# A change to a kernel

A Trainium2 kernel in Tile for eight cores. Each change is traced through the code before it is run; then its result is given, and at the end why.

## The inputs

From the reference program:

~~~python
kernel_name = 'mk_cond_seq_d2_seqx_r2_52c14e'
~~~

The reference program's inputs, by name, type and shape, before any split over the cores:

~~~text
x: bfloat16 [8, 512, 512]
cond_1024: bfloat16 [8, 512]
L0_cond_g1: bfloat16 [512]
L0_cond_w_ada1: bfloat16 [1024, 512]
L0_cond_b_ada1: bfloat16 [1024]
L0_cond_w_qkv: bfloat16 [1536, 512]
L0_cond_b_qkv: bfloat16 [1536]
L0_cond_w_proj: bfloat16 [512, 512]
L0_cond_b_proj: bfloat16 [512]
L0_cond_g2: bfloat16 [512]
L0_cond_w_ada2: bfloat16 [1024, 512]
L0_cond_b_ada2: bfloat16 [1024]
L0_cond_w_fc1: bfloat16 [2048, 512]
L0_cond_b_fc1: bfloat16 [2048]
L0_cond_w_fc2: bfloat16 [512, 2048]
L0_cond_b_fc2: bfloat16 [512]
L1_cond_norm1_w: bfloat16 [512]
L1_cond_film1_w: bfloat16 [512, 1024]
L1_cond_film1_b: bfloat16 [1024]
L1_cond_q_w: bfloat16 [512, 512]
L1_cond_q_b: bfloat16 [512]
L1_cond_k_w: bfloat16 [512, 512]
L1_cond_k_b: bfloat16 [512]
L1_cond_v_w: bfloat16 [512, 512]
L1_cond_v_b: bfloat16 [512]
L1_cond_proj_w: bfloat16 [512, 512]
L1_cond_proj_b: bfloat16 [512]
L1_cond_norm2_w: bfloat16 [512]
L1_cond_film2_w: bfloat16 [512, 1024]
L1_cond_film2_b: bfloat16 [1024]
L1_cond_mlp_w1: bfloat16 [512, 2048]
L1_cond_mlp_b1: bfloat16 [2048]
L1_cond_mlp_w2: bfloat16 [2048, 512]
L1_cond_mlp_b2: bfloat16 [512]
~~~

## The kernel

This version passes the check below. Parts that the changes do not touch are left out, as marked.

~~~python
from contextlib import ExitStack
from concourse import mybir
import concourse.bass as bass
from concourse.libnrt import PhysicalAddress, get_dma_mask_from_physical, logical_to_physical_core_id
from concourse.kernels.custom_comms.operand import DstId, remote_transfer
AF = mybir.ActivationFunctionType
ALU = mybir.AluOpType
AX = mybir.AxisListType
BF = mybir.dt.bfloat16
F16 = mybir.dt.float16
F32 = mybir.dt.float32
I16 = mybir.dt.int16
ALL8 = ("core_a", "core_b", "hbm")
AB = ("core_a", "core_b")
GROUPS = [list(range(8))]
def input_shard_spec():
    return {
        "x": (ALL8, None, None),
        "L0_cond_w_ada1": (ALL8, None),
        "L0_cond_b_ada1": (ALL8,),
        "L0_cond_w_ada2": (ALL8, None),
        "L0_cond_b_ada2": (ALL8,),
# ... lines 23 to 36 left out
def kernel(tc, ins, outs):
    nc = tc.nc
    out = outs[0]
    V, S, G, T = nc.vector, nc.scalar, nc.gpsimd, nc.tensor
    ET = mybir.EngineType
    L0 = lambda n: ins["L0_cond_" + n]
    L1 = lambda n: ins["L1_cond_" + n]
    with ExitStack() as es:
# ... lines 45 to 50 left out
        gp = es.enter_context(tc.psum_pool(name="gp", bufs=2))
        att = ExitStack()
        ap_ = att.enter_context(tc.psum_pool(name="ap", bufs=2))
        op_ = att.enter_context(tc.psum_pool(name="op", bufs=1))
# ... lines 55 to 58 left out
        def gps(dt=F32, n=512):
            return gp.tile([128, n], dt, name="g", tag="g")
        def load(eng, pool, shape, nm, ap):
            t = pool.tile(shape, BF, name=nm)
            eng.dma_start(out=t[:], in_=ap)
            return t
# ... lines 65 to 72 left out
        def brow(nm, ap):
            return load(nc.sync, cp, [128, 512], nm, ap.partition_broadcast(128))
        def after(dma, inst):
            tc.add_manual_dep(dma.ins, inst.ins.name,
                              mybir.DependencyInfo(mybir.DependencyClass.Sync, mybir.DependencyReason.DATA),
                              reason="keep bulk loads behind a small exchange")
        idb = cp.tile([128, 128], BF, name="idb")
        idf = cp.tile([128, 128], F32, name="idf")
        idh = cp.tile([128, 128], F16, name="idh")
        onf = cp.tile([128, 128], F32, name="onf")
        onbb = cp.tile([128, 128], BF, name="onbb")
# ... lines 84 to 91 left out
        cnt = cp.tile([1, 6], F32, name="cnt")
        for i, n in enumerate((1024 * 512, 1536 * 512, 1024 * 512, 512 * 512, 2048 * 512, 2048 * 512)):
            V.memset(cnt[:, i:i + 1], 1.0 / n)
        mhalf = cp.tile([128, 4], F32, name="mhalf")
        V.memset(mhalf[:], -0.5)
        m1536 = cp.tile([128, 1], F32, name="m1536")
        V.memset(m1536[:], -1536.0)
        p1536 = cp.tile([128, 1], F32, name="p1536")
        V.memset(p1536[:], 1536.0)
        selz = cp.tile([128, 4, 32], BF, name="selz")
# ... lines 102 to 104 left out
        bmask = cp.tile([128, 32], BF, name="bmask")
# ... lines 106 to 108 left out
        def rstd_of(ss, n):
            ms = sp.tile([128, 4], F32, name="ms", tag="ms")
            G.tensor_scalar(out=ms[:, :n], in0=ss, scalar1=1e-6, scalar2=None, op0=ALU.add)
            rs = sp.tile([128, 4], F32, name="rstd", tag="rstd")
            G.tensor_tensor(out=rs[:, :n], in0=ms[:, :n], in1=mhalf[:, :n], op=ALU.pow)
            return rs
        def transpose4(src, dst, eng, pool=None):
            ps = (pool or gps)(BF)
            for k in range(4):
                T.transpose(ps[:, 128 * k:128 * k + 128], src[:, 128 * k:128 * k + 128], idb[:])
            v = ps[:].rearrange("p (k c) -> p k c", c=128)
            if eng is S:
                S.activation(dst, v, AF.Copy)
            else:
                V.tensor_copy(dst, v)
        x1a = cp.tile([1, 8, 2], F32, name="x1a")
        x1b = cp.tile([1, 8, 4], F32, name="x1b")
        e1r = st.tile([1, 8, 128], BF, name="e1r")
        e2r = cp.tile([1, 8, 640], BF, name="e2r")
        w1_ = wp.tile([128, 8192], BF, name="w1", tag="w1")
        qkvT = w1_[:, 0:6144].rearrange("p (r f) -> p r f", r=8)
        projT = w1_[:, 6144:8192].rearrange("p (r f) -> p r f", r=8)
        fc1T = wp.tile([128, 8, 1024], BF, name="fc1T", tag="w2")
        fc2T = wp.tile([128, 8, 1024], BF, name="fc2T", tag="w3")
        aw = wp.tile([128, 8, 520], BF, name="aw")
        xdT = rp.tile([128, 4, 512], BF, name="xdT", tag="b")
        turn = [0]
        ring = [(ap_, "sc"), (op_, "po"), (ap_, "sc"), (op_, "pz")]
        def sps(dt=F32, n=512):
            turn[0] += 1
            pool, tag = ring[turn[0] % len(ring)]
            return pool.tile([128, n], dt, name="sps", tag=tag)
# ... lines 141 to 146 left out
        with ss_:
            def share(dst, src, i, acq, **kw):
                kw = kw or dict(repeat="R p f -> S p R f")
                inc = cc.remote_dma_broadcast_einops(dst, src, remote_sem=cc.sems[i], **kw)
                cc.wait_inc(cc.sems[i], inc, acquire=[acq])
            junk = st.tile([128, 1024], BF, name="junk")
            acc = st.tile([128, 2], F32, name="acc")
            accb = st.tile([128, 4], F32, name="accb")
            def sums(a, c0, n, dst, i):
                ps = sps()
                T.matmul(ps[0:1, 0:n], onf[:, 0:1], a[:, 0:n], start=True, stop=True)
                x = st.tile([1, 4], F32, name="x1s%d" % i)
                r = V.tensor_tensor(out=x[:, 0:n], in0=ps[0:1, 0:n], in1=cnt[:, c0:c0 + n], op=ALU.mult)
                share(dst[:], x[:, 0:n], i, dst[:])
                return r
            V.tensor_reduce(out=acc[:, 0:1], in_=wa1[:], axis=AX.X, op=ALU.add, apply_absolute_value=True)
            S.activation(junk[:, 0:768], wqkv[:], AF.Abs, accum_out=acc[:, 1:2])
            cm = st.tile([8, 4], F32, name="cm")
# ... lines 165 to 168 left out
            xt = rp.tile([128, 4, 512], BF, name="xt")
# ... lines 170 to 178 left out
            wpj = s2.tile([128, 4, 256], BF, name="wpj")
# ... lines 180 to 182 left out
            stg = cp.tile([56, 128], BF, name="stg")
# ... lines 184 to 197 left out
            cqh = st.tile([8, 512], F16, name="cqh")
            cq = st.tile([8, 512], BF, name="cq")
            V.tensor_scalar(out=cqh[:], in0=cc_[:], scalar1=cm[:, 2:3], scalar2=1536.0, op0=ALU.mult, op1=ALU.add)
            V.tensor_scalar(out=cq[:], in0=cqh[:], scalar1=1536.0, scalar2=cm[:, 1:2], op0=ALU.subtract, op1=ALU.mult)
            cT = s2.tile([128, 2, 4, 8], BF, name="cT")
# ... lines 203 to 212 left out
            def scales(xr, n, nm):
                ps = sps()
                T.matmul(ps[:, 0:8 * n], onf[0:1, :], xr[:].rearrange("p r f -> p (r f)"), start=True, stop=True)
                isw = cp.tile([128, n], F32, name="isw" + nm)
                sw = cp.tile([128, n], F32, name="sw" + nm)
                V.tensor_reduce(out=isw[:], in_=ps[:, 0:8 * n].rearrange("p (r f) -> p f r", r=8), axis=AX.X,
                                op=ALU.add)
                V.tensor_scalar(out=isw[:], in0=isw[:], scalar1=1e-5, scalar2=None, op0=ALU.max)
                V.reciprocal(sw[:], isw[:])
                return isw, sw
            def tern(w, sc, n, nm, pool=st):
                y = pool.tile([128, n], F16, name="y" + nm)
                V.tensor_scalar(out=y[:], in0=w[:], scalar1=sc, scalar2=1536.0, op0=ALU.mult, op1=ALU.add)
                V.tensor_scalar(out=y[:], in0=y[:], scalar1=1537.0, scalar2=1535.0, op0=ALU.min, op1=ALU.max)
                return y
            def tpost(y, nb):
                ps = sps(F16, 1024)
                for j in range(nb):
                    T.transpose(ps[:, 128 * j:128 * j + 128], y[:, 128 * j:128 * j + 128], idh[:])
                return ps
            def tpevac(ps, nb, dst, eng):
                v = ps[:, 0:128 * nb].rearrange("p (j c) -> p j c", c=128)
                if eng is V:
                    V.tensor_scalar(out=dst, in0=v, scalar1=1536.0, scalar2=None, op0=ALU.subtract)
                else:
                    S.activation(dst, v, AF.Identity, bias=m1536[:, 0:1])
            ssx = st.tile([128, 4], F32, name="ssx")
# ... lines 240 to 242 left out
            xn = rp.tile([128, 4, 512], BF, name="xn", tag="a")
# ... lines 244 to 246 left out
            a1T = st.tile([128, 4, 128], BF, name="a1T")
# ... lines 248 to 253 left out
            e1 = st.tile([8, 128], BF, name="e1")
# ... lines 255 to 257 left out
            qkvS = st.tile([128, 768], BF, name="qkvS")
# ... lines 259 to 265 left out
            def tpb(srcs, nm):
                ps = sps(BF, 1024)
                for j, s in enumerate(srcs):
                    T.transpose(ps[:, 128 * j:128 * j + 128], s, idb[:])
                r = s2.tile([128, 128 * len(srcs)], BF, name=nm)
                S.activation(r[:], ps[:, 0:128 * len(srcs)], AF.Copy)
                return r
# ... lines 273 to 279 left out
            vec = cp.tile([128, 56], F32, name="vec")
            vqb = cp.tile([128, 8], BF, name="vqb")
            projS = st.tile([128, 256], BF, name="projS")
# ... lines 283 to 286 left out
            vrep = s2.tile([128, 4, 8], BF, name="vrep")
            V.tensor_copy(vrep[:], vqb[:, 4:8].unsqueeze(2).to_broadcast([128, 4, 8]))
            pe2 = ap_.tile([128, 1024], F32, name="pe2", tag="sc")
            paw = ap_.tile([128, 1024], F32, name="paw", tag="sc")
# ... lines 291 to 294 left out
            def modrows(er, gb, nm, pool, eng):
                ps = pool()
                T.matmul(ps[:], onb[0:1, :], er[:, 0:4, 0:128], start=True, stop=True)
                a = cp.tile([128, 512], BF, name="modA" + nm)
# ... lines 299 to 301 left out
                b = cp.tile([128, 512], BF, name="modB" + nm)
# ... lines 303 to 308 left out
            xm = [wk_.tile([128, 512], BF, name="xm", tag="xm", bufs=4) for _ in range(4)]
            mq = [sp.tile([128, 3, 2], F32, name="mq", tag="mq") for _ in range(2)]
            ym = [None] * 4
            def mul_a(t, E=V):
                E.tensor_tensor(out=xm[t][:], in0=xn[:, t], in1=A1[:], op=ALU.mult)
            def add_b(t, E=V):
                E.tensor_tensor(out=xm[t][:], in0=xm[t][:], in1=B1[:], op=ALU.add)
# ... lines 316 to 327 left out
            a2T = s2.tile([128, 4, 128], BF, name="a2T")
# ... lines 329 to 338 left out
            e2 = s2.tile([8, 640], BF, name="e2")
            e2f = s2.tile([8, 640], F32, name="e2f")
            aws = s2.tile([128, 520], BF, name="aws")
# ... lines 342 to 352 left out
            def amax(t):
                V.tensor_reduce(out=mq[t // 2][:, 0, t % 2:t % 2 + 1], in_=xm[t][:], axis=AX.X, op=ALU.max,
                                apply_absolute_value=True)
            def step(p):
                V.tensor_scalar(out=mq[p][:, 1], in0=mq[p][:, 0], scalar1=1e-5, scalar2=1.0 / 127, op0=ALU.max,
                                op1=ALU.mult)
            def inv(p):
                V.reciprocal(mq[p][:, 2], mq[p][:, 1])
            def qy(t, E):
                ym[t] = wk_.tile([128, 512], F16, name="qy", tag="qy", bufs=3)
                s_ = mq[t // 2][:, 2, t % 2:t % 2 + 1]
                if E is S:
                    S.activation(ym[t][:], xm[t][:], AF.Identity, scale=s_, bias=p1536[:, 0:1])
                else:
                    V.tensor_scalar(out=ym[t][:], in0=xm[t][:], scalar1=s_, scalar2=1536.0, op0=ALU.mult, op1=ALU.add)
            xqs = [None] * 4
            def finq(t):
                xq = xqs[t] = wk_.tile([128, 512], BF, name="xq", tag="xq", bufs=3)
                V.tensor_scalar(out=xq[:], in0=ym[t][:], scalar1=1536.0, scalar2=mq[t // 2][:, 1, t % 2:t % 2 + 1],
                                op0=ALU.subtract, op1=ALU.mult)
            def fint(t, eng):
                transpose4(xqs[t][:], xdT[:, :, 128 * t:128 * t + 128], eng)
# ... lines 375 to 391 left out
            WQ = qkvT.rearrange("p (k h) c -> p k (h c)", h=2)
            WP = projT.rearrange("p (k h) c -> p k (h c)", h=2)
            qT = rp.tile([128, 4, 512], BF, name="qT", tag="c")
            kT = rp.tile([128, 4, 512], BF, name="kT", tag="d")
            vv = rp.tile([128, 4, 512], BF, name="vv", tag="e")
            isa = lambda i: iswa[:, i:i + 1]
            isb = lambda i: iswb[:, i:i + 1]
            def proj_q(g, hf):
                tk = slice(256 * hf, 256 * hf + 256)
                ps = gps(n=256)
                for k in range(4):
                    T.matmul(ps[:], WQ[:, k, 128 * g:128 * g + 128], xdT[:, k, tk], start=(k == 0), stop=(k == 3))
                V.tensor_scalar(out=qT[:, g, tk], in0=ps[:], scalar1=isa(1), scalar2=col("bqk", g), op0=ALU.mult,
                                op1=ALU.add)
            def proj_k(g, c=slice(0, 512)):
                ps = gps(n=c.stop - c.start)
                for k in range(4):
                    T.matmul(ps[:], WQ[:, k, 512 + 128 * g:640 + 128 * g], xdT[:, k, c], start=(k == 0), stop=(k == 3))
                V.tensor_scalar(out=kT[:, g, c], in0=ps[:], scalar1=isa(1), scalar2=col("bqk", 4 + g), op0=ALU.mult,
                                op1=ALU.add)
            def proj_v(t, ps):
                for k in range(4):
                    T.matmul(ps[:], xdT[:, k, 128 * t:128 * t + 128], WQ[:, k, 1024:1536], start=(k == 0),
                             stop=(k == 3))
            def evac_v(t, ps):
                V.scalar_tensor_tensor(out=vv[:, t], in0=ps[:], scalar=isa(1), in1=bvb[:], op0=ALU.mult, op1=ALU.add)
            col = lambda nm, i: vec[:, rows[nm] + i:rows[nm] + i + 1]
            vps = [op_.tile([128, 512], F32, name="vps", tag=tg) for tg in ("po", "pz")]
# ... lines 420 to 427 left out
        def values2(t):
            ps = vps[1] if t == 1 else gps()
            proj_v(t, ps)
            evac_v(t, ps)
        yf1 = [s2.tile([128, 1024], F16, name="yf1")]
        yf2 = s2.tile([128, 1024], F16, name="yf2")
        G.tensor_scalar(out=yf1[0][:], in0=wf1[:], scalar1=swb[:, 2:3], scalar2=1536.0, op0=ALU.mult, op1=ALU.add)
        G.tensor_scalar(out=yf1[0][:], in0=yf1[0][:], scalar1=1535.0, scalar2=1537.0, op0=ALU.max, op1=ALU.min)
        def tern_fc2():
            G.tensor_scalar(out=yf2[:], in0=wf2[:], scalar1=swb[:, 3:4], scalar2=1536.0, op0=ALU.mult, op1=ALU.add)
            G.tensor_scalar(out=yf2[:], in0=yf2[:], scalar1=1535.0, scalar2=1537.0, op0=ALU.max, op1=ALU.min)
        fc1S = s2.tile([128, 1024], BF, name="fc1S")
        def share_fc1():
            ps = gps(F16, 1024)
            for j in range(8):
                T.transpose(ps[:, 128 * j:128 * j + 128], yf1[0][:, 128 * j:128 * j + 128], idh[:])
            tpevac(ps, 8, fc1S[:].rearrange("p (c j) -> p j c", j=8), V)
            share(fc1T[:], fc1S[:], 6, fc1T[:])
        def share_fc2():
            fc2S = s2.tile([128, 2, 512], BF, name="fc2S")
            ps = gps(F16, 1024)
            for j in range(8):
                T.transpose(ps[:, 128 * j:128 * j + 128], yf2[:, 128 * j:128 * j + 128], idh[:])
            tpevac(ps, 8, fc2S[:].rearrange("p k (c j) -> p j k c", j=4), V)
            share(fc2T[:], fc2S[:].rearrange("p k f -> p (k f)"), 8, fc2T[:])
        e2b = cp.tile([128, 8, 128], BF, name="e2b")
        bvp = cp.tile([128, 512], BF, name="bvp")
        A2 = cp.tile([128, 512], BF, name="modA2")
        B2 = e2b[:, 4:8].rearrange("p r c -> p (r c)")
        ucol = cp.tile([128, 4], F32, name="ucol")
        fcol = [cp.tile([128, 8], F32, name="fcol%d" % i) for i in range(2)]
        e2d = nc.dram_tensor("e2d", [8, 640], BF, kind="Internal").ap()
# ... lines 460 to 462 left out
        def second_rows():
            ps = gps()
            for i in range(2):
                for r in range(8):
                    T.matmul(ps[:, 8 * i + r:8 * i + r + 1], e2r[:, r, 128 + 128 * i:256 + 128 * i], onb[0:1, 0:1],
                             start=True, stop=True)
            yield
            for i, nm in ((0, "n1"), (1, "n2")):
                f = fcol[i]
                V.scalar_tensor_tensor(out=f[:, 0:4], in0=ps[:, 8 * i:8 * i + 4], scalar=1.0,
                                       in1=vec[:, rows[nm]:rows[nm] + 4], op0=ALU.add, op1=ALU.mult)
                V.tensor_copy(f[:, 4:8], ps[:, 8 * i + 4:8 * i + 8])
            yield
            V.scalar_tensor_tensor(out=A2[:], in0=e2b[:, 0:4].rearrange("p r c -> p (r c)"), scalar=1.0, in1=g2b[:],
                                   op0=ALU.add, op1=ALU.mult)
            V.tensor_copy(ucol[:].rearrange("p (h t) -> p h t", h=2), aw[:, 0:2, 256:258])
        late = {}
        def keep_warm(n):
            ps = gps()
            for _ in range(n):
                T.matmul(ps[:], idb[:], bvb[:], start=True, stop=True)
        oT = [rp.tile([128, 4, 256], BF, name="oT%d" % i, tag="f%d" % i) for i in range(2)]
        zs = [cp.tile([128, 256], BF, name="zs%d" % i) for i in range(2)]
        odT = rp.tile([128, 4, 512], BF, name="odT", tag="a")
        x1, x2, x3 = [None] * 4, [None] * 4, [None] * 4
        xdT2 = rp.tile([128, 4, 512], BF, name="xdT2", tag="b")
        SC0 = 32 ** -0.5
        def sumsq(xs, E=S):
            n = len(xs)
            ss = sp.tile([128, 2], F32, name="ss", tag="ss")
            for i, x in enumerate(xs):
                j = wk_.tile([128, 512], BF, name="sqj", tag="qj")
                if E is V:
                    V.scalar_tensor_tensor(out=j[:], in0=x[:], scalar=1.0 / 512, in1=x[:], op0=ALU.mult, op1=ALU.mult,
                                           accum_out=ss[:, i:i + 1])
                    continue
                S.activation(j[:], x[:], AF.Square, scale=512 ** -0.5, accum_out=ss[:, i:i + 1])
            return rstd_of(ss[:, 0:n], n)
        def quant2(xs, dsts, E=V):
            m = sp.tile([128, 3, 2], F32, name="q2", tag="q2")
            for i, x in enumerate(xs):
                V.tensor_reduce(out=m[:, 0, i:i + 1], in_=x[:], axis=AX.X, op=ALU.max, apply_absolute_value=True)
            V.tensor_scalar(out=m[:, 1], in0=m[:, 0], scalar1=1e-5, scalar2=1.0 / 127, op0=ALU.max, op1=ALU.mult)
            V.reciprocal(m[:, 2], m[:, 1])
            ys = []
            for i, x in enumerate(xs):
                y = wk_.tile([128, 512], F16, name="qy", tag="qy", bufs=3)
                if i and E is S:
                    S.activation(y[:], x[:], AF.Identity, scale=m[:, 2, i:i + 1], bias=p1536[:, 0:1])
                else:
                    V.tensor_scalar(out=y[:], in0=x[:], scalar1=m[:, 2, i:i + 1], scalar2=1536.0, op0=ALU.mult, op1=ALU.add)
                ys.append(y)
            for i, y in enumerate(ys):
                V.tensor_scalar(out=dsts[i][:], in0=y[:], scalar1=1536.0, scalar2=m[:, 1, i:i + 1], op0=ALU.subtract,
                                op1=ALU.mult)
        def attn_pair(hf, pool, E=V):
            ts = (2 * hf, 2 * hf + 1)
            tt = lambda t: slice(128 * t, 128 * t + 128)
            def t4(x):
                ps = pool(BF)
                for k in range(4):
                    T.transpose(ps[:, 128 * k:128 * k + 128], x[:, 128 * k:128 * k + 128], idb[:])
                return ps
            def evac(dst, pss, E=V):
                for t, ps in zip(ts, pss):
                    v = ps[:].rearrange("p (k c) -> p k c", c=128)
                    if E is S and t == ts[1]:
                        S.activation(dst[:, :, tt(t)], v, AF.Copy)
                    else:
                        V.tensor_copy(dst[:, :, tt(t)], v)
            pzs, xb = [], []
            for i, t in enumerate(ts):
                tk = slice(128 * i, 128 * i + 128)
                pz = pool(BF, 1024)
                T.transpose(pz[:, 512:640], zs[hf][:, tk], idb[:])
                for g in range(4):
                    T.transpose(pz[:, 128 * g:128 * g + 128], oT[hf][:, g, tk], idb[:])
                pzs.append(pz)
                x = res.tile([128, 512], F32, name="res", tag="res")
                G.tensor_tensor(out=x[:], in0=xt[:, t], in1=bpb[:], op=ALU.add)
                xb.append(x)
            yield
            rz = sp.tile([128, 2, 4, 4], F32, name="rz", tag="rz")
            ot = []
            for i in range(2):
                zv = pzs[i][:, 512:640].rearrange("p (h r) -> p r h", h=4)
                V.reciprocal(rz[:, i, :, 0:2], zv[:, 0:4, 2:4])
                V.reciprocal(rz[:, i, :, 2:4], zv[:, 0:4, 0:2])
            for i in range(2):
                o = wk_.tile([128, 512], BF, name="ot", tag="ot")
                V.tensor_tensor(out=o[:].rearrange("p (a d) -> p a d", d=32),
                                in0=pzs[i][:, 0:512].rearrange("p (a d) -> p a d", d=32),
                                in1=rz[:, i].rearrange("p g h -> p (g h)").unsqueeze(2).to_broadcast([128, 16, 32]),
                                op=ALU.mult)
                ot.append(o)
            yield
            oq = [wk_.tile([128, 512], BF, name="oq", tag="oq") for _ in ts]
            quant2(ot, oq)
            yield
            pss = [t4(oq[0])]
            yield
            pss.append(t4(oq[1]))
            yield
            evac(odT, pss)
            yield
            pss = []
            for t in ts:
                ps = pool()
                for k in range(4):
                    T.matmul(ps[:], odT[:, k, tt(t)], WP[:, k], start=(k == 0), stop=(k == 3))
                pss.append(ps)
                yield
            for i, t in enumerate(ts):
                x1[t] = res.tile([128, 512], F32, name="res", tag="res")
                V.scalar_tensor_tensor(out=x1[t][:], in0=pss[i][:], scalar=isb(1), in1=xb[i][:], op0=ALU.mult, op1=ALU.add)
            rs = sumsq([x1[t] for t in ts], S if hf else V)
            yield
            xm = [wk_.tile([128, 512], BF, name="xm", tag="xm", bufs=4) for _ in ts]
            for i, t in enumerate(ts):
                V.scalar_tensor_tensor(out=xm[i][:], in0=x1[t][:], scalar=rs[:, i:i + 1], in1=A2[:], op0=ALU.mult,
                                       op1=ALU.mult)
                G.tensor_tensor(out=x1[t][:], in0=x1[t][:], in1=bf2b[:], op=ALU.add)
            for i in range(2):
                V.tensor_tensor(out=xm[i][:], in0=xm[i][:], in1=B2, op=ALU.add)
            xq = [wk_.tile([128, 512], BF, name="xq", tag="xq", bufs=3) for _ in ts]
            quant2(xm, xq, S if hf else V)
            yield
            pss = [t4(xq[0])]
            yield
            pss.append(t4(xq[1]))
            yield
            evac(xdT2, pss, S if hf else V)
        pp = att.enter_context(tc.sbuf_pool(name="pp", bufs=4, reuse_waits="tile"))
        fb = att.enter_context(tc.sbuf_pool(name="fb", bufs=1, reuse_waits="tile"))
        units = [(hf, g, kp, pr) for hf in range(2) for g in range(4) for kp in range(2) for pr in range(2)]
        P = {}
        def scores(i):
            hf, g, kp, _ = units[2 * i]
            sc = [ap_.tile([128, 2, 2, 256], F32, name="sc", tag="sc") for _ in range(2)]
            for kt in range(2):
                k0 = 128 * (2 * kp + kt)
                for h in range(4):
                    hp = slice(32 * h, 32 * h + 32)
                    T.matmul(sc[h // 2][:, h % 2, kt], kT[hp, g, k0:k0 + 128], qT[hp, g, 256 * hf:256 * hf + 256],
                             start=True, stop=True)
            for pr in range(2):
                p = P[2 * i + pr] = pp.tile([128, 2, 2, 256], BF, name="pt", tag="pt")
                S.activation(p[:], sc[pr][:], AF.Exp, scale=SC0)
        pacc = {}
        def av(e):
            hf, g, kp, pr = units[e]
            if kp == 0 and pr == 0:
                pacc["o"] = op_.tile([128, 256], F32, name="po", tag="po")
                if g == 0:
                    pacc["z"] = op_.tile([128, 256], F32, name="pz", tag="pz")
            po, pz = pacc["o"], pacc["z"]
            for k2 in range(2):
                kt = 2 * kp + k2
                for j in range(2):
                    h = 2 * pr + j
                    T.matmul(po[32 * h:32 * h + 32, :], vv[:, kt, 128 * g + 32 * h:128 * g + 32 * h + 32], P[e][:, j, k2],
                             start=(kt == 0), stop=(kt == 3))
                for j in range(2):
                    z = 32 * ((2 * pr + j + 2) % 4)
                    T.matmul(pz[z:z + 32, :], selz[:, g], P[e][:, j, k2], start=(kt == 0 and g == 0),
                             stop=(kt == 3 and g == 3))
            if (kp, pr) == (1, 1):
                S.activation(oT[hf][:, g], po[:], AF.Copy)
                if g == 3:
                    V.tensor_copy(zs[hf][:], pz[:])
        nrm = cp.tile([128, 4], F32, name="nrm")
        def norms(src, n, i, c):
            ps = gps(n=n)
            for g in range(4):
                T.matmul(ps[32 * g:32 * g + 32, :], bmask[:], sqs[src, g][:, c], start=True, stop=True)
            V.tensor_reduce(out=nrm[:, i:i + 1], in_=ps[:], axis=AX.X, op=ALU.max)
        sqs = {}
        def square(src, g, c):
            if (src, g) not in sqs:
                sqs[src, g] = pp.tile([128, 512], BF, name="sq", tag="sq", bufs=8)
            G.tensor_tensor(out=sqs[src, g][:, c], in0=(qT, kT)[src][:, g, c], in1=(qT, kT)[src][:, g, c], op=ALU.mult)
        def guard_flag(hf):
            c = slice(256 * hf, 256 * hf + 256)
            norms(0, 256, 0, c)
            yield
            if hf == 0:
                norms(1, 512, 1, slice(0, 512))
                yield
            V.tensor_tensor(out=nrm[:, 2:3], in0=nrm[:, 0:1], in1=nrm[:, 1:2], op=ALU.mult)
            ps = gp.tile([1, 128], F32, name="g", tag="g")
            T.transpose(ps[:], nrm[:, 2:3], idf[:])
            V.tensor_reduce(out=nrm[0:1, 3:4], in_=ps[:], axis=AX.X, op=ALU.max)
            flag = cp.tile([1, 1], mybir.dt.int32, name="flag%d" % hf)
            V.tensor_scalar(out=flag[:], in0=nrm[0:1, 3:4], scalar1=64.0 * 64.0 * 32.0, scalar2=None, op0=ALU.is_gt)
            late["flag", hf] = flag
        def true_max(hf):
            fl = nc.values_load(late["flag", hf][:], min_val=0, max_val=1,
                                skip_runtime_bounds_check_because="is_gt gives 0 or 1")
            flat = lambda t: t[:].rearrange("p g c -> p (g c)")
            with tc.If(fl > 0, preferred_fallthrough_block=False):
                V.memset(zs[hf][:], 1.0)
                with tc.For_i(0, 4) as g, tc.For_i(0, 2) as t:
                    qg = fb.tile([128, 128], BF, name="qg", tag="qg")
                    V.tensor_copy(qg[:], flat(qT)[:, bass.ds(g * 512 + t * 128 + 256 * hf, 128)])
                    kg = fb.tile([128, 512], BF, name="kg", tag="kg")
                    V.tensor_copy(kg[:], flat(kT)[:, bass.ds(g * 512, 512)])
                    vg = fb.tile([128, 4, 128], BF, name="vg", tag="vg")
                    V.tensor_copy(vg[:], vv[:, :, bass.ds(g * 128, 128)])
                    og = fb.tile([128, 128], BF, name="og", tag="og")
                    for h in range(4):
                        hp = slice(32 * h, 32 * h + 32)
                        ps = gps()
                        T.matmul(ps[:], qg[hp, :], kg[hp, :], start=True, stop=True)
                        m = fb.tile([128, 4], F32, name="fm", tag="fm")
                        V.tensor_reduce(out=m[:, 0:1], in_=ps[:], axis=AX.X, op=ALU.max)
                        V.tensor_scalar(out=m[:, 1:2], in0=m[:, 0:1], scalar1=-SC0, scalar2=None, op0=ALU.mult)
                        p = fb.tile([128, 512], BF, name="fp", tag="fp")
                        S.activation(p[:], ps[:], AF.Exp, bias=m[:, 1:2], scale=SC0, accum_out=m[:, 2:3])
                        V.reciprocal(m[:, 3:4], m[:, 2:3])
                        V.tensor_scalar(out=p[:], in0=p[:], scalar1=m[:, 3:4], scalar2=None, op0=ALU.mult)
                        pT = fb.tile([128, 4, 128], BF, name="fpT", tag="fpT")
                        transpose4(p[:], pT[:], V)
                        po = gps(n=128)
                        for kt in range(4):
                            T.matmul(po[hp, :], vg[:, kt, 32 * h:32 * h + 32], pT[:, kt], start=(kt == 0),
                                     stop=(kt == 3))
                        V.tensor_copy(og[hp, :], po[hp, :])
                    V.tensor_copy(flat(oT[hf])[:, bass.ds(g * 256 + t * 128, 128)], og[:])
        def seq(*fs):
            for f in fs:
                r = f()
                if r is not None:
                    yield from r
                yield
        qa, qb = slice(0, 256), slice(256, 512)
        rows2 = second_rows()
        gA, gB = guard_flag(0), guard_flag(1)
        oA, oB = attn_pair(0, gps), attn_pair(1, lambda *a: gps6(*a))
        def kproj(g):
            proj_k(g)
            square(1, g, slice(0, 512))
        def qproj(g, hf):
            proj_q(g, hf)
            square(0, g, (qa, qb)[hf])
        go_ = lambda g: (lambda: next(g, None))
        warm = lambda: keep_warm(2)
        plan = {
            0: [lambda: kproj(1), lambda: qproj(1, 0), tern_fc2], 1: [lambda: values2(2), lambda: values2(3), lambda: kproj(2)],
            2: [lambda: qproj(2, 0), go_(rows2)], 3: [go_(rows2), share_fc1],
            4: [lambda: kproj(3), lambda: qproj(3, 0)], 5: [go_(rows2), lambda: qproj(0, 1), go_(gA)],
            6: [lambda: qproj(1, 1), go_(gA), share_fc2], 7: [go_(gA), lambda: qproj(2, 1)],
            8: [go_(oA), go_(oA), go_(oA)], 9: [warm, lambda: qproj(3, 1)], 10: [go_(oA), go_(oA), go_(oA)],
            11: [go_(gB), go_(oA), go_(gB), go_(oA)], 12: [go_(oA), go_(oA), warm], 13: [warm], 14: [warm], 15: [go_(oA), go_(oA), go_(oA)],
        }
        n = len(units) // 2
# ... lines 718 to 720 left out
        proj_v(1, vps[1])
        keep_warm(2)
        fint(2, V)
        fint(3, V)
# ... lines 725 to 730 left out
        for i in range(n):
# ... lines 732 to 735 left out
            av(2 * i)
            av(2 * i + 1)
            if i == 7:
                for _ in rows2:
                    pass
                cstack.close()
                true_max(0)
        for f in (gB, oA):
            for _ in f:
                pass
        keep_warm(3)
        true_max(1)
        att.close()
        g6 = es.enter_context(tc.psum_pool(name="g6", bufs=6, reuse_waits="tile"))
        hp_ = es.enter_context(tc.sbuf_pool(name="hp", bufs=1, reuse_waits="tile"))
        def gps6(dt=F32, n=512):
            return g6.tile([128, n], dt, name="g6", tag="g6")
        F1 = fc1T[:].rearrange("p (k h) c -> p k (h c)", h=2)
# ... lines 754 to 757 left out
        def fc(hf, W, src, bias, scale, absmax):
            tk = slice(256 * hf, 256 * hf + 256)
            hT[hf] = hp_.tile([128, 16, 256], BF, name="hT", tag="hT%d" % hf)
            if absmax:
                trs[hf] = hp_.tile([128, 4, 256], BF, name="tr", tag="tr", bufs=2)
            for j in range(16):
                ps = gps6(n=256)
                for k in range(4):
                    T.matmul(ps[:], W[:, k, 128 * j:128 * j + 128], src[:, k, tk], start=(k == 0), stop=(k == 3))
                if scale is None:
                    S.activation(hT[hf][:, j], ps[:], AF.Gelu, bias=col(bias, j))
                else:
                    S.activation(hT[hf][:, j], ps[:], AF.Gelu, bias=col(bias, j), scale=scale)
                yield
        def habs(hf, c):
            ab = trs[hf]
            if c > 0:
                ab = hp_.tile([128, 4, 256], BF, name="ab", tag="ab", bufs=2)
            V.tensor_scalar(out=ab[:].bitcast(I16), in0=hT[hf][:, 4 * c:4 * c + 4].bitcast(I16), scalar1=0x7FFF,
                            scalar2=None, op0=ALU.bitwise_and)
            if c > 0:
                V.tensor_tensor(out=trs[hf][:], in0=trs[hf][:], in1=ab[:], op=ALU.max)
        def hquant(hf):
# ... lines 781 to 788 left out
            m = hm[hf] = sp.tile([128, 8], F32, name="hm", tag="hm")
# ... lines 790 to 792 left out
            dg = [wk_.tile([128, 128], BF, name="dg", tag="dg") for _ in range(2)]
            for i in range(2):
                V.tensor_scalar(out=dg[i][:], in0=idb[:], scalar1=m[:, 4 + i:5 + i], scalar2=None, op0=ALU.mult)
            sq = sp.tile([128, 2], BF, name="hs", tag="hs")
# ... lines 797 to 802 left out
            sb = wk_.tile([128, 256], BF, name="sb", tag="sb")
# ... lines 804 to 807 left out
            def scaled(c, E):
                hy = hp_.tile([128, 4, 256], F16, name="hy", tag="hy", bufs=3)
                E.tensor_tensor(out=hy[:], in0=hT[hf][:, 4 * c:4 * c + 4],
                                in1=sb[:].unsqueeze(1).to_broadcast([128, 4, 256]), op=ALU.mult)
                return hy
# ... lines 813 to 818 left out
        def fc2(t):
            hf, i = t // 2, t % 2
            ps = gps6()
            for j in range(16):
                T.matmul(ps[:], hT[hf][:, j, 128 * i:128 * i + 128], F2[:, j], start=(j == 0), stop=(j == 15))
                if j % 4 == 3:
                    yield
            x2[t] = res.tile([128, 512], F32, name="res", tag="res")
            V.scalar_tensor_tensor(out=x2[t][:], in0=ps[:], scalar=hm[hf][:, 6 + i:7 + i], in1=x1[t][:], op0=ALU.mult,
                                   op1=ALU.add)
        hT1 = rp.tile([128, 4, 512], BF, name="hT1", tag="c")
        hT2 = rp.tile([128, 4, 512], BF, name="hT2", tag="b")
        def filmed(x, t, dst, f, E=V):
            rs = sumsq([x])
            yield
            xn_ = wk_.tile([128, 512], BF, name="xnf", tag="xn1")
# ... lines 835 to 845 left out
        TT = rp.tile([128, 4, 512], BF, name="TT", tag="d")
        vp = rp.tile([128, 4, 512], BF, name="vp", tag="e")
        def l1_tt(hf):
            tk = slice(256 * hf, 256 * hf + 256)
            for g in range(4):
                ps = gps6(n=256)
                for k in range(4):
                    T.matmul(ps[:], aw[:, 2 * k + g // 2, 128 * (g % 2):128 * (g % 2) + 128], hT1[:, k, tk],
                             start=(k == 0), stop=(k == 3))
                S.activation(TT[:, g, tk], ps[:], AF.Identity, bias=ucol[:, g:g + 1])
        def l1_vp(t):
            ps = gps6()
            for k in range(4):
                T.matmul(ps[:], hT1[:, k, 128 * t:128 * t + 128], aw[:, 2 * k:2 * k + 2, 264:520], start=(k == 0),
                         stop=(k == 3))
            S.activation(vp[:, t], ps[:], AF.Copy)
            G.tensor_tensor(out=x2[t][:], in0=x2[t][:], in1=bvp[:], op=ALU.add)
        def l1_attn(t):
# ... lines 864 to 867 left out
            m = sp.tile([128, 4], F32, name="am", tag="am")
            V.tensor_reduce(out=m[:, 0:1], in_=ps[:], axis=AX.X, op=ALU.max)
            V.tensor_scalar(out=m[:, 1:2], in0=m[:, 0:1], scalar1=-sc, scalar2=None, op0=ALU.mult)
            p = wk_.tile([128, 512], BF, name="p1", tag="p1", bufs=3)
            S.activation(p[:], ps[:], AF.Exp, bias=m[:, 1:2], scale=sc, accum_out=m[:, 2:3])
            yield
            pT = wk_.tile([128, 4, 128], BF, name="pT", tag="pT")
# ... lines 875 to 881 left out
            x3[t] = res.tile([128, 512], F32, name="res", tag="res")
            V.scalar_tensor_tensor(out=x3[t][:], in0=po[:], scalar=m[:, 3:4], in1=x2[t][:], op0=ALU.mult, op1=ALU.add)
        def mlp1_out(t):
            hf, i = t // 2, t % 2
            ov = out.rearrange("b (p t) f -> p b t f", t=4)
            for c in ((slice(0, 512),) if t < 2 else (slice(0, 256), slice(256, 512))):
# ... lines 888 to 893 left out
                ot = hp_.tile([128, n], BF, name="fo", tag="fo%d%d" % (t, c.start))
                V.tensor_tensor(out=ot[:], in0=ps[:], in1=x3[t][:, c], op=ALU.add)
                pieces.append((ot[:], gas[t][c.start // 256], ov[:, :, t, c]))
        m1 = wp.tile([128, 4, 2048], BF, name="m1", tag="w1")
        m2 = wp.tile([128, 16, 512], BF, name="m2", tag="w2")
        slots = lambda v: v.rearrange("p (r f) -> p r f", r=8)
# ... lines 900 to 903 left out
        pieces = []
        def go(main, *others):
            i = 0
            for _ in main:
                for g, at in others:
                    for a in at:
                        if a == i:
                            next(g, None)
                i += 1
            for g, at in others:
                for a in at:
                    if a >= i:
                        next(g, None)
        for _ in range(3):
            next(oB)
        def each(f, *args):
            for a in args:
                f(*a)
                yield
        bA, bB = each(habs, *[(0, c) for c in range(4)]), each(habs, *[(1, c) for c in range(4)])
        go(fc(0, F1, xdT2, "bf1", isb(2), True), (bA, (4,)), (oB, (6, 7, 7)), (bA, (7,)), (oB, (8, 8, 8, 15)))
        keep_warm(14)
        for f in (oB, bA):
            for _ in f:
                pass
        for h in range(2):
            nc.sync.dma_start(out=m1[:, :, 1024 * h:1024 * h + 1024],
# ... lines 931 to 933 left out
        go(fc(1, F1, xdT2, "bf1", isb(2), True), (hA, (4, 4)), (bB, (5,)), (hA, (8, 8, 9)), (bB, (9,)), (hA, (10, 11, 12)), (bB, (13, 15)))
# ... lines 935 to 945 left out
        for _ in hB:
# ... lines 947 to 954 left out
        for _ in fm[0], fm[1]:
# ... lines 956 to 958 left out
        for _ in fm[2]:
# ... lines 960 to 962 left out
        for _ in fm[3]:
            pass
        at = [l1_attn(t) for t in range(4)]
        fl = []
        def second_film(t):
            fl.append(filmed(x3[t], t, hT2, fcol[1]))
            if t < 3:
                next(fl[t])
# ... lines 971 to 997 left out
        def bias2(t):
            G.tensor_tensor(out=x3[t][:], in0=x3[t][:], in1=mb2b[:], op=ALU.add)
# ... lines 1000 to 1026 left out
~~~

## The check

Each version is built for the chip and then run in the instruction-level simulator with its race detector on. The run must end, and the outputs must be finite and agree with the reference within bounds. A version can fail by a data race, a semaphore race, a deadlock, NaN or inf, wrong values, a read of memory that it has not written, or a refusal by the build. The simulator fills memory that was never written with NaN and refuses most reads of bytes that still belong to an earlier tile. Tile gives a tile its slot at its first write; tiles of one tag take their slots in the order in which the code first writes them, while other ready work may be reordered; a deadlock over slots is found when the kernel is built.

## Change 1, to the kernel above

~~~diff
--- before.py
+++ after.py
@@ -499,15 +499,16 @@
                 S.activation(j[:], x[:], AF.Square, scale=512 ** -0.5, accum_out=ss[:, i:i + 1])
             return rstd_of(ss[:, 0:n], n)
         def quant2(xs, dsts, E=V):
+            n = len(xs)
             m = sp.tile([128, 3, 2], F32, name="q2", tag="q2")
             for i, x in enumerate(xs):
                 V.tensor_reduce(out=m[:, 0, i:i + 1], in_=x[:], axis=AX.X, op=ALU.max, apply_absolute_value=True)
-            V.tensor_scalar(out=m[:, 1], in0=m[:, 0], scalar1=1e-5, scalar2=1.0 / 127, op0=ALU.max, op1=ALU.mult)
-            V.reciprocal(m[:, 2], m[:, 1])
+            V.tensor_scalar(out=m[:, 1, 0:n], in0=m[:, 0, 0:n], scalar1=1e-5, scalar2=1.0 / 127, op0=ALU.max, op1=ALU.mult)
+            V.reciprocal(m[:, 2, 0:n], m[:, 1, 0:n])
             ys = []
             for i, x in enumerate(xs):
                 y = wk_.tile([128, 512], F16, name="qy", tag="qy", bufs=3)
-                if i and E is S:
+                if E is S:
                     S.activation(y[:], x[:], AF.Identity, scale=m[:, 2, i:i + 1], bias=p1536[:, 0:1])
                 else:
                     V.tensor_scalar(out=y[:], in0=x[:], scalar1=m[:, 2, i:i + 1], scalar2=1536.0, op0=ALU.mult, op1=ALU.add)
@@ -515,8 +516,8 @@
             for i, y in enumerate(ys):
                 V.tensor_scalar(out=dsts[i][:], in0=y[:], scalar1=1536.0, scalar2=m[:, 1, i:i + 1], op0=ALU.subtract,
                                 op1=ALU.mult)
-        def attn_pair(hf, pool, E=V):
-            ts = (2 * hf, 2 * hf + 1)
+        def attn_out(ts, pool, E=V):
+            hf, n = ts[0] // 2, len(ts)
             tt = lambda t: slice(128 * t, 128 * t + 128)
             def t4(x):
                 ps = pool(BF)
@@ -526,13 +527,13 @@
             def evac(dst, pss, E=V):
                 for t, ps in zip(ts, pss):
                     v = ps[:].rearrange("p (k c) -> p k c", c=128)
-                    if E is S and t == ts[1]:
+                    if E is S:
                         S.activation(dst[:, :, tt(t)], v, AF.Copy)
                     else:
                         V.tensor_copy(dst[:, :, tt(t)], v)
             pzs, xb = [], []
-            for i, t in enumerate(ts):
-                tk = slice(128 * i, 128 * i + 128)
+            for t in ts:
+                tk = slice(128 * (t % 2), 128 * (t % 2) + 128)
                 pz = pool(BF, 1024)
                 T.transpose(pz[:, 512:640], zs[hf][:, tk], idb[:])
                 for g in range(4):
@@ -544,11 +545,11 @@
             yield
             rz = sp.tile([128, 2, 4, 4], F32, name="rz", tag="rz")
             ot = []
-            for i in range(2):
+            for i in range(n):
                 zv = pzs[i][:, 512:640].rearrange("p (h r) -> p r h", h=4)
                 V.reciprocal(rz[:, i, :, 0:2], zv[:, 0:4, 2:4])
                 V.reciprocal(rz[:, i, :, 2:4], zv[:, 0:4, 0:2])
-            for i in range(2):
+            for i in range(n):
                 o = wk_.tile([128, 512], BF, name="ot", tag="ot")
                 V.tensor_tensor(out=o[:].rearrange("p (a d) -> p a d", d=32),
                                 in0=pzs[i][:, 0:512].rearrange("p (a d) -> p a d", d=32),
@@ -559,10 +560,10 @@
             oq = [wk_.tile([128, 512], BF, name="oq", tag="oq") for _ in ts]
             quant2(ot, oq)
             yield
-            pss = [t4(oq[0])]
-            yield
-            pss.append(t4(oq[1]))
-            yield
+            pss = []
+            for i in range(n):
+                pss.append(t4(oq[i]))
+                yield
             evac(odT, pss)
             yield
             pss = []
@@ -575,61 +576,69 @@
             for i, t in enumerate(ts):
                 x1[t] = res.tile([128, 512], F32, name="res", tag="res")
                 V.scalar_tensor_tensor(out=x1[t][:], in0=pss[i][:], scalar=isb(1), in1=xb[i][:], op0=ALU.mult, op1=ALU.add)
-            rs = sumsq([x1[t] for t in ts], S if hf else V)
+            rs = sumsq([x1[t] for t in ts], E)
             yield
             xm = [wk_.tile([128, 512], BF, name="xm", tag="xm", bufs=4) for _ in ts]
             for i, t in enumerate(ts):
                 V.scalar_tensor_tensor(out=xm[i][:], in0=x1[t][:], scalar=rs[:, i:i + 1], in1=A2[:], op0=ALU.mult,
                                        op1=ALU.mult)
                 G.tensor_tensor(out=x1[t][:], in0=x1[t][:], in1=bf2b[:], op=ALU.add)
-            for i in range(2):
+            for i in range(n):
                 V.tensor_tensor(out=xm[i][:], in0=xm[i][:], in1=B2, op=ALU.add)
             xq = [wk_.tile([128, 512], BF, name="xq", tag="xq", bufs=3) for _ in ts]
-            quant2(xm, xq, S if hf else V)
-            yield
-            pss = [t4(xq[0])]
-            yield
-            pss.append(t4(xq[1]))
-            yield
-            evac(xdT2, pss, S if hf else V)
+            quant2(xm, xq)
+            yield
+            pss = []
+            for i in range(n):
+                pss.append(t4(xq[i]))
+                yield
+            evac(xdT2, pss, E)
         pp = att.enter_context(tc.sbuf_pool(name="pp", bufs=4, reuse_waits="tile"))
         fb = att.enter_context(tc.sbuf_pool(name="fb", bufs=1, reuse_waits="tile"))
-        units = [(hf, g, kp, pr) for hf in range(2) for g in range(4) for kp in range(2) for pr in range(2)]
+        def unit(i):
+            if i < 8:
+                return 0, i // 2, range(2 * (i % 2), 2 * (i % 2) + 2), slice(0, 256)
+            t = (i - 8) // 4
+            return 1, (i - 8) % 4, range(4), slice(128 * t, 128 * t + 128)
         P = {}
         def scores(i):
-            hf, g, kp, _ = units[2 * i]
-            sc = [ap_.tile([128, 2, 2, 256], F32, name="sc", tag="sc") for _ in range(2)]
-            for kt in range(2):
-                k0 = 128 * (2 * kp + kt)
+            hf, g, kts, c = unit(i)
+            nq = c.stop - c.start
+            sc = [ap_.tile([128, 2, len(kts), nq], F32, name="sc", tag="sc") for _ in range(2)]
+            for k, kt in enumerate(kts):
                 for h in range(4):
                     hp = slice(32 * h, 32 * h + 32)
-                    T.matmul(sc[h // 2][:, h % 2, kt], kT[hp, g, k0:k0 + 128], qT[hp, g, 256 * hf:256 * hf + 256],
-                             start=True, stop=True)
+                    T.matmul(sc[h // 2][:, h % 2, k], kT[hp, g, 128 * kt:128 * kt + 128],
+                             qT[hp, g, 256 * hf + c.start:256 * hf + c.stop], start=True, stop=True)
             for pr in range(2):
-                p = P[2 * i + pr] = pp.tile([128, 2, 2, 256], BF, name="pt", tag="pt")
+                p = P[i, pr] = pp.tile([128, 2, len(kts), nq], BF, name="pt", tag="pt")
                 S.activation(p[:], sc[pr][:], AF.Exp, scale=SC0)
         pacc = {}
-        def av(e):
-            hf, g, kp, pr = units[e]
-            if kp == 0 and pr == 0:
-                pacc["o"] = op_.tile([128, 256], F32, name="po", tag="po")
+        def av(i, pr):
+            hf, g, kts, c = unit(i)
+            nq = c.stop - c.start
+            if pr == 0 and kts[0] == 0:
+                if hf == 0 or g % 2 == 0:
+                    pacc["o"] = op_.tile([128, 256 // nq, nq], F32, name="po", tag="po")
                 if g == 0:
-                    pacc["z"] = op_.tile([128, 256], F32, name="pz", tag="pz")
-            po, pz = pacc["o"], pacc["z"]
-            for k2 in range(2):
-                kt = 2 * kp + k2
+                    pacc["z"] = op_.tile([128, nq], F32, name="pz", tag="pz")
+            po, pz = pacc["o"][:, g % 2 if hf else 0], pacc["z"]
+            for k, kt in enumerate(kts):
                 for j in range(2):
                     h = 2 * pr + j
-                    T.matmul(po[32 * h:32 * h + 32, :], vv[:, kt, 128 * g + 32 * h:128 * g + 32 * h + 32], P[e][:, j, k2],
+                    T.matmul(po[32 * h:32 * h + 32, :], vv[:, kt, 128 * g + 32 * h:128 * g + 32 * h + 32], P[i, pr][:, j, k],
                              start=(kt == 0), stop=(kt == 3))
                 for j in range(2):
                     z = 32 * ((2 * pr + j + 2) % 4)
-                    T.matmul(pz[z:z + 32, :], selz[:, g], P[e][:, j, k2], start=(kt == 0 and g == 0),
+                    T.matmul(pz[z:z + 32, :], selz[:, g], P[i, pr][:, j, k], start=(kt == 0 and g == 0),
                              stop=(kt == 3 and g == 3))
-            if (kp, pr) == (1, 1):
-                S.activation(oT[hf][:, g], po[:], AF.Copy)
+            if pr == 1 and kts[-1] == 3:
+                if hf == 0:
+                    S.activation(oT[0][:, g], po[:], AF.Copy)
+                elif g % 2:
+                    S.activation(oT[1][:, g - 1:g + 1, c], pacc["o"][:], AF.Copy)
                 if g == 3:
-                    V.tensor_copy(zs[hf][:], pz[:])
+                    V.tensor_copy(zs[hf][:, c], pz[:])
         nrm = cp.tile([128, 4], F32, name="nrm")
         def norms(src, n, i, c):
             ps = gps(n=n)
@@ -655,15 +664,16 @@
             flag = cp.tile([1, 1], mybir.dt.int32, name="flag%d" % hf)
             V.tensor_scalar(out=flag[:], in0=nrm[0:1, 3:4], scalar1=64.0 * 64.0 * 32.0, scalar2=None, op0=ALU.is_gt)
             late["flag", hf] = flag
-        def true_max(hf):
+        def true_max(ts):
+            hf, c0 = ts[0] // 2, 128 * (ts[0] % 2)
             fl = nc.values_load(late["flag", hf][:], min_val=0, max_val=1,
                                 skip_runtime_bounds_check_because="is_gt gives 0 or 1")
             flat = lambda t: t[:].rearrange("p g c -> p (g c)")
             with tc.If(fl > 0, preferred_fallthrough_block=False):
-                V.memset(zs[hf][:], 1.0)
-                with tc.For_i(0, 4) as g, tc.For_i(0, 2) as t:
+                V.memset(zs[hf][:, c0:c0 + 128 * len(ts)], 1.0)
+                with tc.For_i(0, 4) as g, tc.For_i(0, len(ts)) as t:
                     qg = fb.tile([128, 128], BF, name="qg", tag="qg")
-                    V.tensor_copy(qg[:], flat(qT)[:, bass.ds(g * 512 + t * 128 + 256 * hf, 128)])
+                    V.tensor_copy(qg[:], flat(qT)[:, bass.ds(g * 512 + t * 128 + (256 * hf + c0), 128)])
                     kg = fb.tile([128, 512], BF, name="kg", tag="kg")
                     V.tensor_copy(kg[:], flat(kT)[:, bass.ds(g * 512, 512)])
                     vg = fb.tile([128, 4, 128], BF, name="vg", tag="vg")
@@ -687,7 +697,7 @@
                             T.matmul(po[hp, :], vg[:, kt, 32 * h:32 * h + 32], pT[:, kt], start=(kt == 0),
                                      stop=(kt == 3))
                         V.tensor_copy(og[hp, :], po[hp, :])
-                    V.tensor_copy(flat(oT[hf])[:, bass.ds(g * 256 + t * 128, 128)], og[:])
+                    V.tensor_copy(flat(oT[hf])[:, bass.ds(g * 256 + t * 128 + c0, 128)], og[:])
         def seq(*fs):
             for f in fs:
                 r = f()
@@ -697,7 +707,9 @@
         qa, qb = slice(0, 256), slice(256, 512)
         rows2 = second_rows()
         gA, gB = guard_flag(0), guard_flag(1)
-        oA, oB = attn_pair(0, gps), attn_pair(1, lambda *a: gps6(*a))
+        late["pool"] = gps
+        lp = lambda *a: late["pool"](*a)
+        oA, oB, oC = attn_out((0, 1), gps), attn_out((2,), lp, S), attn_out((3,), lp, S)
         def kproj(g):
             proj_k(g)
             square(1, g, slice(0, 512))
@@ -711,10 +723,11 @@
             2: [lambda: qproj(2, 0), go_(rows2)], 3: [go_(rows2), share_fc1],
             4: [lambda: kproj(3), lambda: qproj(3, 0)], 5: [go_(rows2), lambda: qproj(0, 1), go_(gA)],
             6: [lambda: qproj(1, 1), go_(gA), share_fc2], 7: [go_(gA), lambda: qproj(2, 1)],
-            8: [go_(oA), go_(oA), go_(oA)], 9: [warm, lambda: qproj(3, 1)], 10: [go_(oA), go_(oA), go_(oA)],
-            11: [go_(gB), go_(oA), go_(gB), go_(oA)], 12: [go_(oA), go_(oA), warm], 13: [warm], 14: [warm], 15: [go_(oA), go_(oA), go_(oA)],
+            8: [go_(oA), go_(oA), go_(oA)], 9: [warm, lambda: qproj(3, 1)], 10: [go_(oA), go_(oA), go_(oA), go_(gB)],
+            11: [go_(gB), go_(oA), go_(oA), go_(oA)], 12: [go_(oB), go_(oB), go_(oA)], 13: [warm], 14: [warm],
+            15: [go_(oA), go_(oA), go_(oA), go_(oB)],
         }
-        n = len(units) // 2
+        n = 16
         scores(0)
         finq(2)
         finq(3)
@@ -733,18 +746,21 @@
                 scores(i + 1)
             for f in plan.get(i, ()):
                 f()
-            av(2 * i)
-            av(2 * i + 1)
+            av(i, 0)
+            av(i, 1)
             if i == 7:
                 for _ in rows2:
                     pass
                 cstack.close()
-                true_max(0)
-        for f in (gB, oA):
-            for _ in f:
-                pass
+                true_max((0, 1))
+            if i == 11:
+                for _ in gB:
+                    pass
+                true_max((2,))
+        for _ in oA:
+            pass
         keep_warm(3)
-        true_max(1)
+        true_max((3,))
         att.close()
         g6 = es.enter_context(tc.psum_pool(name="g6", bufs=6, reuse_waits="tile"))
         hp_ = es.enter_context(tc.sbuf_pool(name="hp", bufs=1, reuse_waits="tile"))
@@ -914,16 +930,20 @@
                 for a in at:
                     if a >= i:
                         next(g, None)
-        for _ in range(3):
-            next(oB)
+        late["pool"] = gps6
         def each(f, *args):
             for a in args:
                 f(*a)
                 yield
         bA, bB = each(habs, *[(0, c) for c in range(4)]), each(habs, *[(1, c) for c in range(4)])
-        go(fc(0, F1, xdT2, "bf1", isb(2), True), (bA, (4,)), (oB, (6, 7, 7)), (bA, (7,)), (oB, (8, 8, 8, 15)))
-        keep_warm(14)
-        for f in (oB, bA):
+        next(oC)
+        next(oC)
+        next(oB)
+        next(oB)
+        go(fc(0, F1, xdT2, "bf1", isb(2), True), (oC, (0,)), (oB, (1, 2)), (oC, (6, 6, 9, 10)), (oB, (10,)), (oC, (11,)),
+           (oB, (14, 14)))
+        keep_warm(8)
+        for f in (oC, bA):
             for _ in f:
                 pass
         for h in range(2):
~~~

### Trace

1. Hunks in order.
 - `quant2`: `n = len(xs)`, slices `m[:, 1, 0:n]` and `m[:, 2, 0:n]`, and the S choice loses its `i and`.
 - `attn_pair(hf, ...)` becomes `attn_out(ts, ...)`, with loops over `n` and `E` passed to `sumsq` and the last `evac`.
 - `units` becomes `unit(i)`. `scores` and `av` take new shapes for tags "sc", "pt", "po" and "pz".
 - `true_max(ts)` gains `c0`.
 - Generators are now oA (0,1), oB (2,) and oC (3,), with a late-bound pool `lp`.
 - `plan` is rearranged, and a third `true_max` runs at i == 11.
 - The fc(0) `go` schedule has new oB and oC positions.

2. Units by hand. i=0 gives (0, 0, kt 0..1, 0:256) and i=7 gives (0, 3, kt 2..3, 0:256). i=8 gives (1, 0, kt 0..3, 0:128), i=11 has g=3 with 0:128, i=12 has g=0 with 128:256, and i=15 has g=3 with 128:256. Every (g, kt, query) is covered once.

3. Is the score tile still aligned to banks? For hf=1 it is `[128, 2, 4, 128]` F32, 4096 bytes, as `[128,2,2,256]` was. Heads h%2 = 0 and 1 start at bytes 0 and 2048, so each head stays in its own bank. The four row tiles (K=32 at partitions 32h) therefore write four different banks across the two tiles, and the row-tile collision of the Trainium skill's PSUM page does not arise. Each matmul writes 128 columns with start and stop. The queries are `qT[hp, g, 256 + c.start:256 + c.stop]`: 256:384, then 384:512. The exp reads all 1024 written values. "pt" keeps its 2048 bytes; scores(i+1) before av(i) leaves four live tiles, and bufs=4.

4. Does sharing one "po" bank between g even and g odd lose sums? At i=8, g=0 allocates `[128, 2, 128]`, and `po` is column block 0. av(8,0) writes quadrants 0 and 1 for kt 0..3, and av(8,1) writes quadrants 2 and 3. At i=9, g=1 starts kt=0 in block 1 of the same bank. By the Trainium skill's PSUM page, the first-matmul flag clears bits over bank × quadrant but keeps the data. Block 0 has had its kt=3 by then, so nothing more accumulates there. Matmuls kt 1..3 find the bits of block 1 set and add. Then `elif g % 2` copies `pacc["o"][:]`, [128,2,128], to `oT[1][:, g - 1:g + 1, c]`, the same shape. The sums survive.

5. "pz": `[128, 128]` at g=0 of each t. The start at kt=0, g=0 occurs once in each of quadrants 2, 3, 0, 1; the stop is at g=3. It sits in another bank than po. `zs[hf][:, c]` receives 128 columns. At i=12 a new pz waits for the copy of i=11, which is already written in program order. For hf=0 the tile is `[128, 1, 256]` with index 0, evacuated at i = 1, 3, 5, 7, so the old behaviour is kept.

6. Is `po` legal, now an access pattern rather than a tile? `po[32 * h:32 * h + 32, :]` slices a 2-D pattern, a form already used in `flat(qT)[:, ...]`. The partition start still comes from dim 0.

7. Call counts of `attn_out`. With n=2 there are yields after transposes, ot, quant2, t4, t4, evac, mm, mm, sumsq, quant2, t4, t4: twelve, and call 13 evacuates to xdT2. oA gets 3 (i=8), 3 (i=10), 3 (i=11), 1 (i=12) and 3 (i=15), which is 13. fc(0) reads xdT2 columns 0:256 afterwards, and they are complete.
 With n=1 there are nine yields, and call 10 ends it. oB gets 2 (i=12), 1 (i=15), 2 before `go`, then 1, 2, 10, 14, 14: ten in all. This matters because oB is absent from the drain list; it finishes exactly. oC gets 2, then 0, 6, 6, 9, 10, 11 (eight), and `for f in (oC, bA)` runs the rest. fc(1) and the m1 load over tag "w1" come after both.

8. Does oB read its inputs too early? Its first call is at i=12. `oT[1][:, g, 0:128]` and `zs[1][:, 0:128]` were written in av(9,1), av(11,1) and true_max((2,)). oC first runs after av(15,1) and true_max((3,)). The slice `128 * (t % 2)` gives 0 for t=2 and 128 for t=3, matching c. A2 is complete, because rows2 is drained at i=7.

9. Is flag 1 ready for true_max at i=11? gB's first call is at i=10, and norms needs squares of all four g in qb. qproj(0,1), (1,1), (2,1), (3,1) are at i = 5, 6, 7, 9. Its second call, at i=11, writes `late["flag", 1]`; `for _ in gB` finds it ended or ends it. nrm[:,1:2] was left by gA at i=7.

10. Does the new If at i=11 starve "g" (bufs=2)? oA calls 7, 8 and 9 all run at i=11. Two matmul tiles are taken, then both are read by the x1 instructions. gB's two tiles are read within their own calls. scores(12) has already read its sc tiles. No gps tile is live across the block, so ps, the transpose tile and po inside it get slots.

11. Indices of `true_max`. For (2,): read g*512 + 256, write g*256, memset 0:128. For (3,): read g*512 + 384, write g*256 + 128, memset 128:256. For (0,1) they are as before. The largest read end is 3*512+384+128 = 2048, in bounds.

12. Other gps slots. i=10: t4, t4, evac, then norms. i=12: oB takes one pz and reads it in the next call. i=15: oA's two t4 tiles are evacuated before anything else asks. `lp` is gps at that point; `late["pool"] = gps6` is set before oC's first call and before oB's call 4. Between att.close() and that line no generator runs. In the fc(0) phase at most one tile of oB or oC is held between calls, beside fc's own, out of six.

13. SBUF tags. "res": x1[0], x1[1], xb2, xb3 and x1[2] are five live, then xb2 frees before x1[3]. The old pair held x1[0], x1[1], xb2, xb3 and x1[2] as well, so the peak does not rise. "xq" (bufs=3): oB's one from position 10 and oC's one from 11, two live. "xm": one each. "oq": oB's is read at call 4, before oC's call 3. "rstd": oA's is made at i=11 and used at i=12 with none in between; oB's is made at position 2 and used at 10, while oC's is made at 10. oC's call runs first at 10, so two rstd tiles are briefly live, and oB's readers are written after oC's allocation. The bufs of `sp` are in left-out lines. With one slot oC's write, on Pool, would wait for oB's reader, on VectorE, which does not depend on it. Besides, `mq = [sp.tile(..., tag="mq") for _ in range(2)]` makes two tiles of one tag in `sp` without a bufs argument, so the default is likely at least two. "ms" and "ss" are read at once. That closes it.

14. Unwritten bytes: with n=1, `m[:, r, 1]`, `rz[:, 1]` and `ss[:, 1]` are never written. The reads are `0:n`, `rz[:, i]` with i=0, and `ss[:, 0:n]`. None is touched.

15. Engine legality: E=S in `evac` is a PSUM read with Copy to SBUF, and E=S in `sumsq` is Square with `accum_out`; both were in use for hf=1. quant2 now runs on V, with the same formula.

16. Weighing. No fault was found in coverage, order, slots or shapes. The riskiest new access is the shared po bank, closed by `start=(kt == 0)` coming only after the even g's `stop=(kt == 3)`; next is the rstd overlap at position 10, closed because oB's reader does not depend on oC's write. The forecast is that the version should pass.

Verdict before the run: it passes the check (chance of passing: 88 in 100).

### Result

The version passed the check.

## Why change 1 passed

A near version deadlocked:

~~~text
concourse.bass_interp.DeadlockException: Deadlock detected!
Tile g_1485 (needed by I-1452, BassTileConditionalBlock from kernel.py::672) is waiting for a slot of tag 'g' (without tag= or offset=, a tile's tag is its name) of pool 'gp' (bufs=2); all of that tag's slots are held by g_1401, g_1406.
If the tiles on a line above must be live at the same time, raise bufs= for their tag or give some of them another tag.
Core 0, ins I-1576, InstMatmult from kernel.py::611 deadlocked waiting for instruction I-1452, BassTileConditionalBlock from kernel.py::672 to start in instruction I-1576
[cut]
~~~

From that version to this one:

~~~diff
--- before.py
+++ after.py
@@ -725,5 +725,5 @@
             6: [lambda: qproj(1, 1), go_(gA), share_fc2], 7: [go_(gA), lambda: qproj(2, 1)],
             8: [go_(oA), go_(oA), go_(oA)], 9: [warm, lambda: qproj(3, 1)], 10: [go_(oA), go_(oA), go_(oA), go_(gB)],
-            11: [go_(gB), go_(oA), go_(oA)], 12: [go_(oA), go_(oB), go_(oB), go_(oA)], 13: [warm], 14: [warm],
+            11: [go_(gB), go_(oA), go_(oA), go_(oA)], 12: [go_(oB), go_(oB), go_(oA)], 13: [warm], 14: [warm],
             15: [go_(oA), go_(oA), go_(oA), go_(oB)],
         }
~~~

The easiest place to break is the PSUM tag "g" (bufs=2) around the new `true_max((2,))` at i == 11. Inside its `tc.If`, `ps = gps()`, the tile of `transpose4` and `po` all need slots, and the block is scheduled as one unit.

In `attn_out((0, 1), gps)` calls 7 and 8 each write a projection tile. Only call 9 reads both, in the `x1[t]` instructions. The `plan` row `11: [go_(gB), go_(oA), go_(oA), go_(oA)]` reaches call 9 before the block, after six earlier calls at i = 8 and 10, so both slots can be released.

The near version had `11: [go_(gB), go_(oA), go_(oA)]` and put call 9 at i=12. Two unread tiles then crossed the conditional, while their readers were written after it. The message says this: `g_1485`, needed by the `BassTileConditionalBlock` I-1452, waits for tag 'g', with both slots held by `g_1401` and `g_1406`. The message does not name their writers, but by the printed code the projection tiles of calls 7 and 8 are the only tiles of that tag still unread when the block is reached. The matmul I-1576 waits for that block.

The deciding rule comes from the code's bufs=2 and the message: a tile whose reader is written after the block, and is not reordered ahead of it, keeps its slot through it.

The trace in hindsight. The forecast was right. Step 10 decided it: calls 7, 8 and 9 of oA all run at i=11, so no tile of "g" is live across the conditional. The call counts of step 7 recount correctly: 13 for oA, 10 for oB, and eight for oC before its drain. One detail of step 9 is wrong: `nrm[:, 1:2]` is written by `norms(1, 512, 1, slice(0, 512))` in gA's second call, at i=6; the call at i=7 only forms the flag. The conclusion stands, because both come before gB. Step 13 rested on an inference, because the bufs of `sp` is in left-out lines; two "rstd" tiles do overlap at position 10, and the pass settles that they fit. It also settles, for the simulator, the shared "po" bank of step 4. Behaviour on a chip is not run.

To carry over. When a conditional block that takes slots from a small PSUM tag is inserted between generator steps, count the tiles of that tag written before it whose last reader comes after it, and check that enough slots remain for the block.
